# A change to a kernel

A Trainium2 kernel in raw Bass. Each change is traced through the code before it is run; then its result is given, and at the end why.

## The inputs

From the reference program:

~~~python
kernel_name = 'mk_adaln_d1_jaxref_r4_8db7de'
~~~

The reference program's inputs, by name, type and shape:

~~~text
L0_attn_in_features: float32 [8, 512, 256]
L0_attn_q_proj_weight: float32 [256, 256]
L0_attn_k_proj_weight: float32 [256, 256]
L0_attn_v_proj_weight: float32 [256, 256]
L0_attn_o_proj_weight: float32 [256, 256]
L0_ffn_ln_g: float32 [256]
L0_ffn_ln_b: float32 [256]
L0_ffn_wq: float32 [256, 256]
L0_ffn_wk: float32 [256, 256]
L0_ffn_wv: float32 [256, 256]
L0_ffn_wo: float32 [256, 256]
L0_ffn_gate_w: float32 [8, 256]
L0_ffn_w1: float32 [8, 256, 1024]
L0_ffn_b1: float32 [8, 1024]
L0_ffn_w2: float32 [8, 1024, 256]
L0_ffn_b2: float32 [8, 256]
L0_c: float32 [8, 256]
L0_wmod: float32 [256, 1536]
~~~

## The kernel

This version passes the check below. Parts that the changes do not touch are left out, as marked.

~~~python
from contextlib import ExitStack
import numpy as np
import concourse.bass as bass
from concourse import mybir
F32 = mybir.dt.float32
BF16 = mybir.dt.bfloat16
I32 = mybir.dt.int32
ALU = mybir.AluOpType
ACT = mybir.ActivationFunctionType
AX_X = mybir.AxisListType.X
P = 128
LN_EPS = 1e-5
GATE_MIN = 0.25
NEWTON = 3
GUESS_STEPS = 3
# ... lines 16 to 21 stand in the diff
M_PARTS = 3
SLICES = 8
# ... lines 24 to 26 left out
BLANK_SLICES = ((3, 7), (6, 7))
TILES = 2
TILE_ROWS = 64
PASSES = (2, 1)
MAX_ROW = 61
ONES_DMAS = 18
UNIT_HEADS = 8
GROUP = 4
BATCHES = 8
LOOPS = BATCHES - 2
UNITS = ((0, 1), (2, 3, 4, 5))
T_STEPS = 4
VALUES_SLOT = (3, 1)
ROWS_AFTER = 2
NORMALISE_AFTER = 3
TURN_SLOT = 1
NEWTON_PIECE = 3 + GUESS_STEPS
# ... lines 44 to 47 left out
    first = head_at(k) * TILES // GROUP * TILE_ROWS
    return slice(first, first + TILE_ROWS)
def column_of(a, g, i, k):
    per = GROUP // TILES
    return (g % (UNIT_HEADS // GROUP) * PASSES[a] + i) * per + head_at(k) % per
PIECES = {"ffn_sum": 2, "expert_in": 2, "expert_out": 4}
# ... lines 54 to 82 stand in the diff
                    else:
# ... lines 84 to 112 stand in the diff
def place_at(plan, ats, items):
    for at, item in zip(ats, items, strict=True):
        plan.setdefault(at, []).extend(in_pieces(*item) if item[0] in PIECES else [item])
def steps_of_attention(off, a):
    return [(off, a, s) for s in range(T_STEPS * HEADS[a] // GROUP)]
def layernorm_items(off, n):
    return [("layernorm", off, n, piece) for piece in range(LN_PIECES)]
def place_norm(plan, ats, off, n):
    place_at(plan, ats, layernorm_items(off, n))
def features_items(off, n):
    return [("to_features", off, n, c) for c in range(2)]
def v_items(a, off):
    return [("v", off, a, t) for t in range(T_STEPS)]
def qk_items(a, off):
    return [("qk", off, a, t, oc, half) for t in range(2) for oc in range(2) for half in range(2)]
def out_items(off):
    return [("attention_out", off, t) for t in range(T_STEPS)]
def place_experts(plan, off, at):
# ... lines 131 to 133 left out
    for j, start in ((0, at + 4 * SLOTS), (1, at + 8 * SLOTS)):
# ... lines 135 to 142 left out
        if j == 0:
            items.append(("load_expert_in", off, 1))
        place_at(plan, (start + 2, start + 2 * SLOTS), [("expert_out", off, j, k) for k in range(2)])
# ... lines 146 to 178 stand in the diff
    place(beside, 7, [("bias_part", 0, 0), ("bias_columns", 0)])
    place_at(beside, (11, 13), [("head_features", 1, 0, 0), ("head_features", 1, 0, 1)])
# ... lines 181 to 198 left out
    place(beside, n1 + 36, [("stacks", 1, 3)])
    place_experts(beside, 0, n1 + 15)
# ... lines 201 to 208 stand in the diff
    place_at(beside, (11, 13), [("head_features", 1, 0, 0), ("head_features", 1, 0, 1)])
    place_at(beside, (15, 17, 19, 23), out_items(1))
# ... lines 211 to 218 left out
    for u, at in zip(UNITS[1], (88, 103, 135, 167), strict=True):
# ... lines 220 to 222 left out
    place(beside, n1 + 48, [("load_gate", 1), ("load_expert_in", 1, 0), ("load_expert_out", 1, 0)])
# ... lines 224 to 232 stand in the diff
        return ["scores%d" % ((GROUP * item[3] + item[4]) % 3)]
# ... lines 234 to 242 left out
BANKS = ("scores0", "scores1", "scores2", "max0", "max1", "max2", "out", "side")
# ... lines 244 to 247 left out
        count = dict.fromkeys(BANKS, 0)
        unfinished = set()
        assert len(set(items)) == len(items)
        for item in items:
# ... lines 252 to 266 left out
        for bank in BANKS:
            begun[bank] += turns * count[bank]
    return fills, per_loop
def build(nc, x, wq1, wk1, wv1, wo1, ln_g, ln_b, wq2, wk2, wv2, wo2, w1, b1, w2, b2, c, wmod, out):
    _, S, D = x.shape
    E, _, F = w1.shape
    T = S // P
    C = D // P
    FT = F // P
# ... lines 276 to 279 left out
    q_dram = [nc.dram_tensor("q_parts0", (2, SLICES, D, S), BF16, kind="Internal").ap(),
              nc.dram_tensor("q_parts1", (2, C, SLICES, P, S), BF16, kind="Internal").ap()]
    k_dram = [nc.dram_tensor("k_parts0", (2, SLICES, D, S), BF16, kind="Internal").ap(),
              nc.dram_tensor("k_parts1", (2, C, SLICES, P, S), BF16, kind="Internal").ap()]
    mod_dram = nc.dram_tensor("mod_rows", (BATCHES, 4 * D), F32, kind="Internal").ap()
    with ExitStack() as ctx:
# ... lines 286 to 289 left out
        def sem(name):
            return ctx.enter_context(nc.semaphore(name))
        region = {b: psum("bank_" + b, [P, 512])[:, :] for b in BANKS}
        outb, side = region["out"], region["side"]
        ident = sb("ident", [P, P])
        causal = sb("causal", [P, S])
        zeros = sb("zeros", [P, P], BF16)
        q_stack = [sb("q_stack%d" % n, [P, UNIT_HEADS, S], BF16) for n in range(3)]
        k_stack = [sb("k_stack%d" % n, [P, UNIT_HEADS, S], BF16) for n in range(3)]
        probs = [sb("probs%d" % n, [P, GROUP, S]) for n in range(2)]
        v_tile = [sb("v_tile%d" % a, [P, T, HEADS[a], WIDTH[a] + 1]) for a in range(2)]
        w_qkv = [[sb("w%s%d" % (n, a), [P, C, D]) for n in "qkv"] for a in range(2)]
        w_o = [sb("wo%d" % a, [P, C, D]) for a in range(2)]
# ... lines 303 to 307 left out
        x1 = sb("x1", [P, T, D])
        x_res = sb("x_res", [P, T, D])
        normed = [sb("normed%d" % n, [P, T, D]) for n in range(2)]
        ffn_x = normed[1]
        ffn_xT_next = sb("ffn_xT_next", [P, C, S])
        ffn_xT = sb("ffn_xT", [P, C, S])
        act_T = sb("act_T", [P, C, S])
        parts = [sb("parts%s" % n, [P, 3, C, S], BF16) for n in "qk"]
# ... lines 316 to 327 left out
        mod_bc = sb("mod_bc", [P, 3, D])
        gb_bc = sb("gb_bc", [P, D])
        b2_bc = sb("b2_bc", [P, 2, D])
        mod_T = sb("mod_T", [P, 2 * C, BATCHES])
        mod_cur = sb("mod_cur", [P, 2 * C])
        b1_T = sb("b1_T", [P, E * FT])
        b1_cur = sb("b1_cur", [P, 2, FT])
        lng_T = sb("lng_T", [P, C])
        lnb_T = sb("lnb_T", [P, C])
        stats = sb("stats", [P, 3, T, 6])
        mean_var = sb("mean_var", [P, 3, T, 2])
        rstd = sb("rstd", [P, 3, T])
        root = sb("root", [P, 3, 2, T])
        c_T = sb("c_T", [P, C, BATCHES])
        silu = sb("silu", [P, 3, C, BATCHES])
# ... lines 343 to 345 left out
        mod_row = hidden_T[0:BATCHES, 0:4, :]
# ... lines 347 to 351 left out
        stage_w = [stage(w_in, C * D * i, (C, D)) for i in range(4)]
        stage_w2 = [stage(w_out, C * D * i, (C, D)) for i in range(2)]
        stage_b1 = stage(w_out, 2 * C * D, (1, P))[:, 0, :]
        stage_mod = probs[0][:, :, :].rearrange("p a s -> p (a s)")[:, 0:C * 768].rearrange("p (c n) -> p c n", c=C)
        stage_mod2 = probs[1][:, :, :].rearrange("p a s -> p (a s)")[:, 0:C * 768].rearrange("p (c n) -> p c n", c=C)
        filled = {b: sem("filled_" + b) for b in BANKS}
# ... lines 358 to 371 stand in the diff
        ones_in = sem("ones_in")
# ... lines 373 to 377 left out
        x_kept = sem("x_kept")
# ... lines 379 to 382 left out
        normed_made = [sem("normed_made%d" % n) for n in range(3)]
# ... lines 384 to 386 left out
        parts_stored = [sem("parts_stored%d" % a) for a in range(2)]
        stack_loaded = [sem("stack_loaded%d" % u) for u in range(6)]
# ... lines 389 to 394 left out
        ffn_scaled = sem("ffn_scaled")
        ffn_x_made = sem("ffn_x_made")
# ... lines 397 to 399 left out
        w_out_loaded = sem("w_out_loaded")
# ... lines 401 to 406 stand in the diff
            if value > 0:
# ... lines 408 to 416 stand in the diff
                             if i[0] not in PIECES or i[-1] == PIECES[i[0]] - 1]
                for turn in range(LOOPS if name == "loop" else 1):
                    for item in items:
                        if item[0] in share:
                            fs = [(bank, turn * per_loop[bank] + n) for bank, n in filled_by(name, item)]
                            share[item[0]](item[1] + turn + (LOOPS if name == "after" else 0), fs, *item[2:])
# ... lines 423 to 426 left out
        def buffer_of(u, b):
            if (b == 0 and u < 2 or b == BATCHES - 1 and u >= 2):
                return (u + 1) % 3
            return u % 3
# ... lines 431 to 444 left out
        def unit_of(a, h):
            return UNITS[a][h // UNIT_HEADS]
# ... lines 447 to 452 stand in the diff
            for j in range(2):
                sp.sem_inc(y_stored[j], 1)
            sp.sem_inc(y_made, 1)
            def load_x(b, f):
                wait(sp, normed_made[0], T * b)
                sp.dma_start(x_in[:, :, :], x[b].rearrange("(t p) d -> p t d", p=P)).then_inc(x_loaded, 16)
            def load_residual(b, f):
                wait(sp, x1_made, T * b)
# ... lines 461 to 466 stand in the diff
                wait(sp, y_made, 2 * b + 1)
                sp.dma_start(gb_bc[:, :], mod_dram[b, 3 * D:4 * D].partition_broadcast(P)).then_inc(gate_loaded, 16)
                for j in range(2):
                    sp.dma_start(b2_bc[:, j, :], b2[(b * 2 + j) % E].partition_broadcast(P)).then_inc(gate_loaded, 16)
            hidden_fill = {}
            def expert_in(b, f, j, n):
# ... lines 473 to 478 stand in the diff
                    bank, _ = hidden_fill[0]
                    wait(sp, filled[bank], number(hidden_fill[0]) + 1)
# ... lines 481 to 486 stand in the diff
                if half == 0:
                    return
                wait(sp, split_made[a], 8 * b + 2 * (2 * t + oc) + 2)
                dram = (q_dram, k_dram)[t][a][b % 2]
                dst = dram[:, oc * P:(oc + 1) * P, :] if a == 0 else dram[oc]
                dst = dst.rearrange("i p s -> p i s")
                for at, (part, n, again) in zip(FIRST_SLICES[a], (Q_COPIES, K_COPIES)[t], strict=True):
                    src = parts[t][:, part:part + 1, oc, :].broadcast_to([P, n, S]) if again else parts[t][:, part:part + n, oc, :]
# ... lines 495 to 517 stand in the diff
                per, at = GROUP // TILES, column_of(a, g, PASSES[a] - 1, 0)
                wait(sp, max_split[a], 4 * groups * b + 4 * g + 4)
                for m in range(M_PARTS):
                    dst = q_stack[buffer_of(u, b)][MAX_ROW + m:P:TILE_ROWS, at:at + per, :]
                    sp.dma_start(dst.rearrange("p h (q t) -> p (h q) t", t=P), max_parts[:, g % 2, m, :]).then_inc(max_stored[a][g % 2], 16)
            def expert_out(b, f, j, k):
                if k == 0:
                    return
# ... lines 526 to 544 stand in the diff
                for i in range(2):
# ... lines 546 to 548 left out
                for oc in range(C):
                    dst = q_dram[1][n, oc, BLANK_SLICES[1][0]:SLICES].rearrange("i p s -> p i s")
                    sp.dma_start(dst, blank[:, 0:2, :]).then_inc(ones_in, 16)
            for n in range(3):
                for t in range(TILES):
# ... lines 554 to 568 stand in the diff
        def _(pool):
            pool.memset(ident[:, :], 0.0).then_inc(const_made, 1)
# ... lines 571 to 614 left out
            def scores(b, f, a, s, k):
# ... lines 616 to 621 left out
                pool.affine_select(out=tile, in_=tile, compare_op=ALU.is_ge, fill=0.0, base=0,
# ... lines 623 to 629 stand in the diff
                    pool.tensor_tensor(ffn_x[:, t, :], ffn_x[:, t, :], mod_bc[:, 2, :], ALU.add).then_inc(ffn_x_made, 1)
            def attention_out(b, f, t):
# ... lines 632 to 656 left out
            def newton_step(b, n, part):
# ... lines 658 to 665 left out
                elif part % 4 == 2:
                    ins = pool.tensor_scalar(t, t, 1.5, None, ALU.add)
# ... lines 668 to 680 stand in the diff
                if t == 0 and oc == 0 and half == 0:
                    other, count = previous(a, b)
                    wait(act, parts_stored[other], 16 * copies * count)
# ... lines 684 to 692 left out
            def to_features(b, f, n, cc):
                if n == 0:
                    return
                (bank, _), = f
                wait(act, filled[bank], number(f[0]) + 1)
# ... lines 698 to 703 stand in the diff
                q0 = (s % T) * P if CAUSAL[a] else 0
# ... lines 705 to 745 left out
            def bias_columns(b, f):
                for j in range(2):
                    e = (b * 2 + j) % E
                    nc.scalar.activation(b1_cur[:, j, :], b1_T[:, e * FT:(e + 1) * FT], ACT.Copy).then_inc(b1_made, 1)
            def keep_v(b, f):
                wait(act, values_done[1], steps_of[1] * b)
                nc.scalar.activation(v_tile[1][:, :, :, 0:WIDTH[1]], v_next[:, :, :, :], ACT.Copy).then_inc(v_kept, 1)
            def ffn_sum(b, f, mc):
                sum_fill[0] = f[0]
            sum_fill = {}
            def keep_x(b, f):
                if sum_fill:
# ... lines 758 to 802 stand in the diff
            def to_features(b, f, n, cc):
# ... lines 804 to 967 left out
            def expert_out(b, f, j, k, part):
# ... lines 969 to 974 left out
                for ft in range(2 * part, 2 * part + 2):
                    ins = pe.matmul(region[bank][:, 0:D], hidden_T[:, ft, k * P:(k + 1) * P],
# ... lines 977 to 990 stand in the diff
                    wait(dve, rstd_made[n], ROOT_STEPS * b + part)
# ... lines 992 to 995 left out
# ... lines 996 to 1001 stand in the diff
# ... lines 1002 to 1017 left out
                elif piece > NEWTON_PIECE:
                    half = piece - NEWTON_PIECE - 1
# ... lines 1020 to 1025 stand in the diff
            def to_features(b, f, n, cc):
# ... lines 1027 to 1094 left out
            def expert_out(b, f, j, k):
                (bank, _), = f
                wait(dve, filled[bank], number(f[0]) + 1)
# ... lines 1098 to 1136 stand in the diff
            dve.wait_ge(gate_step, 7)
# ... lines 1138 to 1154 stand in the diff
_OUTS = [((8, 512, 256), "float32")]
def kernel(**inputs):
# ... lines 1157 to 1160 left out
    for name in _INS:
        a = np.ascontiguousarray(inputs[name])
        arrays[f"in_{name}_dram"] = a
        args.append(nc.dram_tensor(f"in_{name}_dram", a.shape, mybir.dt.from_np(a.dtype), kind="ExternalInput").ap())
    for i, (shape, dtype) in enumerate(_OUTS):
        dt = mybir.dt.from_np(np.dtype(dtype))
        args.append(nc.dram_tensor(f"out_{i}_dram", shape, dt, kind="ExternalOutput").ap())
# ... lines 1168 to 1170 left out
~~~

## The check

Each version is built for the chip and then run in the instruction-level simulator with its race detector on. The run must end, and the outputs must be finite and agree with the reference within bounds. A version can fail by a data race, a semaphore race, a deadlock, NaN or inf, wrong values, a read of memory that it has not written, or a refusal by the build. The simulator fills memory that was never written with NaN and refuses most reads of bytes that still belong to an earlier tile.

## Change 1, to the kernel above

~~~diff
--- before.py
+++ after.py
@@ -16,6 +16,7 @@
 ROOT_STEPS = GUESS_STEPS + 1 + 4 * NEWTON
 MASKED = -1e30
 LEAD = 8
+FIRST_LEAD = 7
 HEADS = (16, 32)
 WIDTH = (16, 8)
 CAUSAL = (True, False)
@@ -54,29 +55,37 @@
 SLOTS = GROUP
 def in_pieces(*item):
     return [(*item, part) for part in range(PIECES[item[0]])]
-def attention(main, lead, beside, handed=(), hand_on=None):
+def one_each(steps):
+    return [(step,) for step in steps]
+def attention(main, lead, beside, handed=(), hand_on=None, rows_after=(ROWS_AFTER, ROWS_AFTER), sooner={}):
     out, waiting = [], {}
     for at, item in handed:
         waiting.setdefault(at, []).append(item)
+    def later(at, item):
+        at = sooner.get(item, at)
+        if at is not None:
+            waiting.setdefault(at, []).append(item)
     count = max(len(main), len(lead))
     early = set()
     for p in range(count):
-        for half in (range(2), range(2, SLOTS)):
-            for k in half:
-                if p < len(main):
+        steps = lead[p] if p < len(lead) else ()
+        for h, half in enumerate((range(2), range(2, SLOTS))):
+            if p < len(main):
+                for k in half:
                     out.append(("scores", *main[p], k))
-            for k in half:
-                if p < len(lead) and k not in early:
-                    out.append(("maxima", *lead[p], k))
-                early.discard(k)
+            if len(steps) == 2:
+                out += [("maxima", *steps[h], k) for k in range(GROUP)]
+            elif steps:
+                out += [("maxima", *steps[0], k) for k in half if k not in early]
+            early.difference_update(half)
             ready = [item for k in half for item in waiting.pop((p, k), [])]
             out += sorted(ready, key=lambda item: item[0] != "values")
             for k in half:
                 for item in beside.pop(p * SLOTS + k, []):
                     if item[0] == "maxima_early":
-                        if p + 1 < len(lead):
+                        if p + 1 < len(lead) and lead[p + 1]:
                             early.add(item[1])
-                            out.append(("maxima", *lead[p + 1], item[1]))
+                            out.append(("maxima", *lead[p + 1][0], item[1]))
                     elif item[0] == "values_early":
                         early.add("values")
                         out.append(("values", *main[p]))
@@ -84,29 +93,28 @@
                         out.append(item)
         if p < len(main):
             off, a, s = main[p]
-            at = (p + 1, VALUES_SLOT[a])
             if "values" in early:
                 early.discard("values")
             else:
-                waiting.setdefault(at, []).append(("values", *main[p]))
+                later((p + 1, VALUES_SLOT[a]), ("values", *main[p]))
             if s % T_STEPS == T_STEPS - 1:
                 half = p * 2 + 2 + VALUES_SLOT[a] // 2 + 1
-                waiting.setdefault((half // 2, half % 2 * 2 + 1), []).append(("sums_out", *main[p]))
-        if p < len(main):
-            off, a, s = main[p]
-            if s % T_STEPS == T_STEPS - 1:
-                waiting.setdefault((p + NORMALISE_AFTER, TURN_SLOT), []).append(("normalise", off, a, s // T_STEPS))
-        if p < len(lead) and lead[p][2] % GROUP == GROUP - 1:
-            waiting.setdefault((p + ROWS_AFTER, TURN_SLOT), []).append(("max_rows", lead[p][0], lead[p][1], lead[p][2] // GROUP))
+                later((half // 2, half % 2 * 2 + 1), ("sums_out", *main[p]))
+                later((p + NORMALISE_AFTER, TURN_SLOT), ("normalise", off, a, s // T_STEPS))
+        for off, a, s in steps:
+            if s % GROUP == GROUP - 1:
+                later((p + rows_after[a], TURN_SLOT), ("max_rows", off, a, s // GROUP))
     for p, k in sorted(waiting):
         if hand_on is None:
             out += waiting[p, k]
         else:
-            hand_on += [((p - count, k), (i[0], i[1] - 1, *i[2:])) for i in waiting[p, k]]
+            hand_on += [((p - count, k), i) for i in waiting[p, k]]
     for slot in sorted(beside):
         assert slot >= count * SLOTS
         out += [item for item in beside[slot] if not item[0].endswith("_early")]
     return out
+def turn_on(handed):
+    return sorted((at, (i[0], i[1] - 1, *i[2:])) for at, i in handed)
 def place(plan, at, items, every=1):
     for n, item in enumerate(items):
         plan.setdefault(at + n * every, []).append(item)
@@ -146,33 +154,51 @@
         if j == 0:
             plan[start + 2 * SLOTS].append(("load_expert_out", off, 1))
 def sections():
-    start = [("load_x", 0), *layernorm_items(0, 0)]
-    before = [("load_mod", 0), *features_items(0, 0), ("load_x", 1)]
-    before += v_items(0, 0) + qk_items(0, 0)
-    before += [("stacks", 0, 0), ("stacks", 0, 1), *layernorm_items(1, 0), *features_items(1, 0),
-               ("load_residual", 0), ("load_gate", 0)]
-    ahead = steps_of_attention(0, 0) + steps_of_attention(1, 0)
-    before += attention([], ahead[:LEAD], {})
+    norm = layernorm_items(0, 0)
+    start = [("load_x", 0), *norm[:NEWTON_PIECE + 1]]
+    norm_1, qk_0 = layernorm_items(1, 0), qk_items(0, 0)
+    first = [*norm[NEWTON_PIECE + 1:], ("load_x", 1), *features_items(0, 0)]
+    for n, item in enumerate(qk_0):
+        first.append(item)
+        if n == 7:
+            first.append(("stacks", 0, 0))
+        first += norm_1[n - 3:n - 2] if 3 <= n < 7 else norm_1[4:NEWTON_PIECE + 1] if n == 7 else []
+    second = v_items(0, 0)
+    before = [("stacks", 0, 1)]
     beside = {}
-    place_at(beside, range(1, 17, 2), qk_items(0, 1))
+    place(beside, 1, norm_1[NEWTON_PIECE + 1:])
+    place_at(beside, (5, 7), features_items(1, 0))
+    place(beside, 8, [("load_residual", 0), ("load_mod", 0)])
+    place_at(beside, (17, 21, 25), qk_items(0, 1)[:3])
+    ahead = one_each(steps_of_attention(0, 0) + steps_of_attention(1, 0))
+    early = []
+    before += attention([], ahead[:FIRST_LEAD], beside, hand_on=early, sooner={("max_rows", 0, 0, 0): (4, 1)})
+    beside = {}
+    place_at(beside, (1, 5, 9, 13, 17), qk_items(0, 1)[3:])
     place(beside, 18, [("stacks", 1, 0)])
-    place(beside, 36, [("stacks", 1, 1)])
+    place(beside, 38, [("stacks", 1, 1)])
     place_at(beside, (67, 67, 69, 69), v_items(0, 1))
-    place(beside, 76, [("head_features", 0, 0, 0), ("head_features", 0, 0, 1)])
-    place_at(beside, (78, 78, 80, 80), out_items(0))
-    place(beside, 82, [("load_residual", 1)])
-    place_norm(beside, (82, 82, 83, 83, 83, 83, 83, 84, 85), 0, 1)
-    place(beside, 86, [("ffn_input", 0, 0), ("ffn_input", 0, 1), ("load_mod", 1)])
-    place(beside, 93, features_items(0, 1))
-    place_norm(beside, (89, 89, 90, 90, 90, 90, 90, 91, 92), 0, 2)
-    place(beside, 96, features_items(0, 2))
-    place_at(beside, (98, 98, 100, 100), v_items(1, 0))
-    place_at(beside, (103, 103, 106, 106, 109, 109, 111, 111), qk_items(1, 0))
-    place(beside, 114, [("stacks", 0, 2), ("stacks", 0, 3), ("keep_v", 0), ("keep_x", 0)])
-    first = []
-    before += attention(steps_of_attention(0, 0) + steps_of_attention(1, 0), ahead[LEAD:], beside, hand_on=first)
-    before += attention([], steps_of_attention(0, 1)[:LEAD], {}, hand_on=first)
-    first = sorted((at, (i[0], i[1] + 1, *i[2:])) for at, i in first)
+    place_at(beside, (72, 72), [("head_features", 0, 0, 0), ("head_features", 0, 0, 1)])
+    place_at(beside, (75, 75, 77, 77), out_items(0))
+    place(beside, 82, [("load_residual", 1), ("load_gate", 0)])
+    place_norm(beside, (77, 79, 79, 80, 80, 80, 80, 85, 86), 0, 1)
+    place_norm(beside, (87, 88, 88, 89, 89, 89, 89, 93, 94), 0, 2)
+    place(beside, 91, [("load_mod", 1)])
+    place_at(beside, (95, 97), features_items(0, 2))
+    place_at(beside, (99, 101, 103, 105, 107, 109, 111, 113), qk_items(1, 0))
+    place(beside, 113, [("stacks", 0, 2)])
+    place_at(beside, (115, 117, 118, 119), v_items(1, 0))
+    place_at(beside, (121, 123), features_items(0, 1))
+    place(beside, 124, [("keep_v", 0), ("keep_x", 0)])
+    place(beside, 126, [("stacks", 0, 3)])
+    first_2 = steps_of_attention(0, 1)[:LEAD]
+    ahead = ahead[FIRST_LEAD:]
+    ahead += [()] * (30 - len(ahead)) + [tuple(first_2[0:2]), tuple(first_2[2:4])]
+    handed = []
+    before += attention(steps_of_attention(0, 0) + steps_of_attention(1, 0), ahead, beside, early, handed,
+                        rows_after=(1, ROWS_AFTER), sooner={("normalise", 0, 0, 3): (17, 3), ("max_rows", 0, 1, 0): None})
+    before += attention([], [tuple(first_2[4:6]), tuple(first_2[6:8])], {1: [("max_rows", 0, 1, 0)]}, hand_on=handed)
+    handed.sort()
     n1 = SLOTS * T_STEPS * HEADS[1] // GROUP
     beside = {}
     place(beside, 0, [("load_x", 2), ("load_expert_in", 0, 0), ("load_expert_out", 0, 0), ("stacks", 0, 4)])
@@ -201,8 +227,8 @@
     place(beside, n1 + 64, [("load_gate", 1)])
     ahead = steps_of_attention(0, 1)[LEAD:] + steps_of_attention(2, 0) + steps_of_attention(1, 1)[:LEAD]
     left = []
-    loop = attention(steps_of_attention(0, 1) + steps_of_attention(2, 0), ahead, beside, first, left)
-    assert first == sorted(left)
+    loop = attention(steps_of_attention(0, 1) + steps_of_attention(2, 0), one_each(ahead), beside, handed, left)
+    assert handed == turn_on(left)
     beside = {}
     place(beside, 0, [("stacks", 0, 4), ("load_expert_in", 0, 0), ("load_expert_out", 0, 0)])
     place(beside, 7, [("bias_part", 0, 0), ("bias_columns", 0)])
@@ -224,9 +250,9 @@
     place(beside, n1 + 56, [("bias_part", 1, 0), ("bias_columns", 1)])
     place_experts(beside, 1, 2 * n1 + 3)
     ahead = steps_of_attention(0, 1)[LEAD:] + steps_of_attention(1, 1)
-    after = attention(steps_of_attention(0, 1) + steps_of_attention(1, 1), ahead, beside, first)
+    after = attention(steps_of_attention(0, 1) + steps_of_attention(1, 1), one_each(ahead), beside, handed)
     after = [item for item in after if item != ("keep_x", 2)]
-    return (("start", start), ("before", before), ("loop", loop), ("after", after))
+    return (("start", start), ("first", first), ("second", second), ("before", before), ("loop", loop), ("after", after))
 def banks_of(item):
     kind = item[0]
     if kind == "scores":
@@ -358,14 +384,19 @@
         drained = {b: sem("drained_" + b) for b in BANKS}
         const_made = sem("const_made")
         small_in = sem("small_in")
+        first_in = sem("first_in")
         weights_in = sem("weights_in")
+        ffn_weights_in = sem("ffn_weights_in")
         mod_in = sem("mod_in")
+        gates_in = sem("gates_in")
+        affine_in = sem("affine_in")
         silu_step = sem("silu_step")
         silu_exp = sem("silu_exp")
         pro_filled = sem("pro_filled")
         pro_drained = sem("pro_drained")
         gate_step = sem("gate_step")
         mod_rows_made = sem("mod_rows_made")
+        mod_cols_made = sem("mod_cols_made")
         mod_stored = sem("mod_stored")
         perm_done = sem("perm_done")
         ones_made = sem("ones_made")
@@ -401,6 +432,7 @@
         b1_made = sem("b1_made")
         y_made = sem("y_made")
         y_stored = [sem("y_stored%d" % j) for j in range(2)]
+        main_names = ("before", "loop", "after")
         def number(fill):
             return fill[1]
         def wait(eng, semaphore, value):
@@ -408,9 +440,9 @@
                 eng.wait_ge(semaphore, value)
         def filled_by(name, item):
             return fills[name, item] if (name, item) in fills else fills[name, (*item, 0)]
-        def walk(eng, share, in_pieces=False, start=False):
+        def walk(eng, share, names, in_pieces=False):
             for name, items in plan:
-                if (name == "start") != start:
+                if name not in names:
                     continue
                 if not in_pieces:
                     items = [i[:-1] if i[0] in PIECES else i for i in items
@@ -447,6 +479,20 @@
         stack_dmas = [4 + 4, 4 + 4, 2 + 2, 2 + 2, 2 + 2, 2 + 2]
         copies = 4 * len(Q_COPIES)
         steps_of = [T * h // GROUP for h in HEADS]
+        def load_stack(eng, b, u, dram, stack, rows):
+            a = 0 if u in UNITS[0] else 1
+            at = u % 2 * UNIT_HEADS
+            per = GROUP // TILES
+            columns = UNIT_HEADS // TILES * PASSES[a]
+            src = dram[0][b % 2] if a == 0 else dram[1][b % 2, (u - 2) // 2]
+            src = src.rearrange("i (d h) s -> (i d) h s", d=WIDTH[a])[:, at:at + UNIT_HEADS, :]
+            src = src.rearrange("(i r) (g t k) s -> t i r g (k s)", r=TILE_ROWS, t=TILES, k=per)
+            for t in range(TILES):
+                dst = stack[buffer_of(u, b)][t * TILE_ROWS:(t + 1) * TILE_ROWS, 0:columns, :]
+                dst = dst.rearrange("r (g i k) s -> r g i (k s)", i=PASSES[a], k=per)
+                for i in range(PASSES[a]):
+                    eng.dma_start(dst[0:rows, :, i, :], src[t][i][0:rows]).then_inc(stack_loaded[u], 16)
+        products = TILE_ROWS - P // SLICES
         block = ctx.enter_context(nc.Block())
         @block.sync
         def _(sp):
@@ -461,6 +507,8 @@
                 sp.dma_start(x_again[:, :, :], x[b].rearrange("(t p) d -> p t d", p=P)).then_inc(residual_loaded, 16)
             def load_mod(b, f):
                 wait(sp, ffn_x_made, T * b)
+                if b == 0:
+                    sp.wait_ge(mod_stored, 16)
                 sp.dma_start(mod_bc[:, :, :].rearrange("p v d -> p (v d)"),
                              mod_dram[b, 0:3 * D].partition_broadcast(P)).then_inc(mod_loaded, 16)
             def load_gate(b, f):
@@ -473,6 +521,9 @@
                 hidden_fill[0] = f[0]
             def load_expert_in(b, f, j):
                 e = (b * 2 + j) % E
+                if b == 0 and j == 0:
+                    sp.wait_ge(pro_drained, 9)
+                    sp.wait_ge(perm_done, 4)
                 if j == 0:
                     wait(sp, y_made, 2 * b + 1)
                 else:
@@ -481,6 +532,9 @@
                 sp.dma_start(w_in[:, :, :], w1[e].rearrange("(c p) n -> p c n", p=P)).then_inc(w_in_loaded, 16)
             def load_expert_out(b, f, j):
                 e = (b * 2 + j) % E
+                if b == 0 and j == 0:
+                    sp.wait_ge(pro_drained, 9)
+                    sp.wait_ge(perm_done, 4)
                 wait(sp, y_made, 2 * b + j + 1)
                 sp.dma_start(w_out[:, :, :], w2[e].rearrange("(f p) n -> p f n", p=P)).then_inc(w_out_loaded, 16)
             def qk(b, f, a, t, oc, half):
@@ -495,23 +549,13 @@
                     sp.dma_start(dst[:, at:at + n, :], src).then_inc(parts_stored[a], 16)
             def stacks(b, f, u):
                 a = 0 if u in UNITS[0] else 1
-                d = WIDTH[a]
-                buf = buffer_of(u, b)
                 wait(sp, parts_stored[a], 16 * copies * (b + 1))
                 wait(sp, *buffer_free(u, b))
-                at = u % 2 * UNIT_HEADS
-                per = GROUP // TILES
-                columns = UNIT_HEADS // TILES * PASSES[a]
-                products = TILE_ROWS - P // SLICES
-                for dram, stack, rows in ((q_dram, q_stack, TILE_ROWS), (k_dram, k_stack, products)):
-                    src = dram[0][b % 2] if a == 0 else dram[1][b % 2, (u - 2) // 2]
-                    src = src.rearrange("i (d h) s -> (i d) h s", d=d)[:, at:at + UNIT_HEADS, :]
-                    src = src.rearrange("(i r) (g t k) s -> t i r g (k s)", r=TILE_ROWS, t=TILES, k=per)
-                    for t in range(TILES):
-                        dst = stack[buf][t * TILE_ROWS:(t + 1) * TILE_ROWS, 0:columns, :]
-                        dst = dst.rearrange("r (g i k) s -> r g i (k s)", i=PASSES[a], k=per)
-                        for i in range(PASSES[a]):
-                            sp.dma_start(dst[0:rows, :, i, :], src[t][i][0:rows]).then_inc(stack_loaded[u], 16)
+                if b == 0 and u == 0:
+                    sp.wait_ge(ones_in, 16 * ONES_DMAS)
+                load_stack(sp, b, u, q_dram, q_stack, TILE_ROWS)
+                if b or u:
+                    load_stack(sp, b, u, k_dram, k_stack, products)
             def max_rows(b, f, a, g):
                 groups = HEADS[a] // GROUP
                 u = unit_of(a, g * GROUP)
@@ -526,19 +570,9 @@
                 wait(sp, y_made, 2 * b + j + 2)
                 half = out[b].rearrange("(j t p) d -> j p t d", j=2, p=P)[j]
                 sp.dma_start(half, y_out[:, j, :, :]).then_inc(y_stored[j], 16)
-            walk(sp, {"load_x": load_x}, start=True)
-            with nc.allow_non_contiguous_dma("a few kilobytes"):
-                for cc in range(C):
-                    sp.dma_start(c_T[:, cc, :], c[:, cc * P:(cc + 1) * P].rearrange("b p -> p b")).then_inc(small_in, 16)
-                sp.dma_start(lng_T[:, :], ln_g.rearrange("(c p) -> p c", p=P)).then_inc(small_in, 16)
-                sp.dma_start(lnb_T[:, :], ln_b.rearrange("(c p) -> p c", p=P)).then_inc(small_in, 16)
-            sp.dma_start(stage_mod, wmod[:, 0:768].rearrange("(c p) n -> p c n", p=P)).then_inc(mod_in, 16)
-            sp.dma_start(stage_mod2, wmod[:, 768:1536].rearrange("(c p) n -> p c n", p=P)).then_inc(mod_in, 16)
-            sp.dma_start(stage_b1[0:E * FT, :], b1.rearrange("e (f p) -> (e f) p", p=P)).then_inc(weights_in, 16)
+            walk(sp, {"load_x": load_x}, ("start",))
             for i, w in enumerate((wq1, wk1, wv1, wo1)):
-                sp.dma_start(stage_w[i], w.rearrange("(c p) n -> p c n", p=P)).then_inc(weights_in, 16)
-            for w, st in ((wq2, stage_w2[0]), (wk2, stage_w2[1]), (wv2, w_qkv[1][2][:, :, :]), (wo2, w_o[1][:, :, :])):
-                sp.dma_start(st, w.rearrange("(c p) n -> p c n", p=P)).then_inc(weights_in, 16)
+                sp.dma_start(stage_w[i], w.rearrange("(c p) n -> p c n", p=P)).then_inc(first_in if i < 2 else weights_in, 16)
             sp.wait_ge(ones_made, 2)
             for n in range(2):
                 src = blank[:, 0:2, :]
@@ -554,15 +588,12 @@
                     rows = slice((t + 1) * TILE_ROWS - P // SLICES, (t + 1) * TILE_ROWS)
                     sp.dma_start(k_stack[n][rows, :, :], ones.unsqueeze(1).broadcast_to([P // SLICES, UNIT_HEADS, S]))\
                       .then_inc(ones_in, 16)
-            sp.wait_ge(mod_rows_made, 6)
+            walk(sp, {"load_x": load_x, "qk": qk, "stacks": stacks}, ("first",))
+            sp.wait_ge(mod_rows_made, 4)
             sp.dma_start(mod_dram[:, :], mod_row[:, :, :].rearrange("b v d -> b (v d)")).then_inc(mod_stored, 16)
-            sp.wait_ge(mod_stored, 16)
-            sp.wait_ge(pro_drained, 9)
-            sp.wait_ge(perm_done, 4)
-            sp.wait_ge(ones_in, 16 * ONES_DMAS)
             walk(sp, {"load_x": load_x, "load_residual": load_residual, "load_mod": load_mod, "load_gate": load_gate,
                       "load_expert_in": load_expert_in, "load_expert_out": load_expert_out, "qk": qk,
-                      "stacks": stacks, "max_rows": max_rows, "expert_in": expert_in, "expert_out": expert_out})
+                      "stacks": stacks, "max_rows": max_rows, "expert_in": expert_in, "expert_out": expert_out}, main_names)
             for j in range(2):
                 sp.wait_ge(y_stored[j], 16 * BATCHES + 1)
         @block.gpsimd
@@ -623,7 +654,7 @@
                                    pattern=[[0, GROUP], [1, P]], channel_multiplier=-1).then_inc(masked_made, 1)
             def ffn_input(b, f, half):
                 for t in range(2 * half, 2 * half + 2):
-                    wait(pool, normed_made[1], T * b + t + 1)
+                    wait(pool, normed_made[1], T * (b - 1) + t + 1)
                     pool.tensor_tensor(ffn_x[:, t, :], normed[1][:, t, :], mod_bc[:, 1, :], ALU.mult).then_inc(ffn_scaled, 1)
                 for t in range(2 * half, 2 * half + 2):
                     wait(pool, ffn_scaled, T * b + t + 1)
@@ -668,13 +699,32 @@
                 else:
                     ins = pool.tensor_tensor(y, t, y, ALU.mult)
                 ins.then_inc(rstd_made[n], 1)
-            walk(pool, {"layernorm": layernorm}, start=True)
+            walk(pool, {"layernorm": layernorm, "qk": qk}, ("start", "first"))
             walk(pool, {"layernorm": layernorm, "qk": qk, "max_rows": max_rows, "scores": scores, "ffn_input": ffn_input, "bias_part": bias_part,
-                        "attention_out": attention_out, "expert_out": expert_out})
+                        "attention_out": attention_out, "expert_out": expert_out}, main_names)
         @block.scalar
         def _(act):
-            act.wait_ge(small_in, 64)
+            with nc.allow_non_contiguous_dma("a few kilobytes"):
+                for cc in range(C):
+                    act.dma_start(c_T[:, cc, :], c[:, cc * P:(cc + 1) * P].rearrange("b p -> p b")).then_inc(small_in, 16)
+            mod_cols = wmod.rearrange("(c p) n -> p c n", p=P)
+            act.dma_start(stage_mod[:, :, 0:512], mod_cols[:, :, 0:512]).then_inc(mod_in, 16)
+            act.wait_ge(small_in, 16 * C)
             nc.scalar.activation(silu[:, 0, :, :], c_T[:, :, :], ACT.Exp, scale=-1.0).then_inc(silu_exp, 1)
+            act.dma_start(stage_mod[:, :, 512:768], mod_cols[:, :, 512:768]).then_inc(gates_in, 16)
+            act.dma_start(stage_mod2, mod_cols[:, :, 768:1536]).then_inc(gates_in, 16)
+            act.dma_start(stage_b1[0:E * FT, :], b1.rearrange("e (f p) -> (e f) p", p=P)).then_inc(ffn_weights_in, 16)
+            for w, st in ((wq2, stage_w2[0]), (wk2, stage_w2[1]), (wv2, w_qkv[1][2][:, :, :]), (wo2, w_o[1][:, :, :])):
+                act.dma_start(st, w.rearrange("(c p) n -> p c n", p=P)).then_inc(ffn_weights_in, 16)
+            def stacks(b, f, u):
+                if b or u:
+                    return
+                wait(act, parts_stored[0], 16 * copies)
+                act.wait_ge(ones_in, 16 * ONES_DMAS)
+                load_stack(act, b, u, k_dram, k_stack, products)
+                with nc.allow_non_contiguous_dma("a few kilobytes"):
+                    act.dma_start(lng_T[:, :], ln_g.rearrange("(c p) -> p c", p=P)).then_inc(affine_in, 16)
+                    act.dma_start(lnb_T[:, :], ln_b.rearrange("(c p) -> p c", p=P)).then_inc(affine_in, 16)
             def qk(b, f, a, t, oc, half):
                 (bank, n), = f
                 wait(act, filled[bank], number(f[0]) + 1)
@@ -698,6 +748,8 @@
                 if n == 1:
                     nc.scalar.activation(ffn_xT_next[:, cc, :], region[bank], ACT.Copy).then_inc(drained[bank], 1)
                 else:
+                    if b == 0 and cc == 0:
+                        act.wait_ge(affine_in, 32)
                     nc.scalar.activation(act_T[:, cc, :], region[bank], ACT.Identity, bias=lnb_T[:, cc:cc + 1],
                                          scale=lng_T[:, cc:cc + 1]).then_inc(drained[bank], 1)
             def scores(b, f, a, s, k):
@@ -758,45 +810,31 @@
                     bank, _ = sum_fill[0]
                     wait(act, drained[bank], number(sum_fill[0]) + 1)
                 nc.scalar.activation(ffn_xT[:, :, :], ffn_xT_next[:, :, :], ACT.Copy).then_inc(x_kept, 1)
+            walk(act, {"qk": qk, "stacks": stacks, "v": v}, ("first", "second"))
             walk(act, {"bias_columns": bias_columns, "keep_v": keep_v, "keep_x": keep_x, "ffn_sum": ffn_sum,
                        "qk": qk, "v": v, "to_features": to_features, "scores": scores, "sums_out": sums_out,
-                       "head_features": head_features, "expert_in": expert_in, "gelu_table": gelu_table, "gelu": gelu})
+                       "head_features": head_features, "expert_in": expert_in, "gelu_table": gelu_table, "gelu": gelu}, main_names)
         @block.tensor
         def _(pe):
             pe.wait_ge(const_made, 7)
             for k in range(4):
                 pe.matmul(outb[:, k * P:(k + 1) * P], zeros[:, :], zeros[:, :], start=True, stop=True)
-            maxb = (region["max0"], region["max1"])
-            pe.wait_ge(weights_in, 16 * 9)
-            n = 0
-            for i in range(4):
+            def turn_weight(i, bank):
                 for ic in range(C):
-                    if n >= 2:
-                        pe.wait_ge(pro_drained, n - 1)
                     for oc in range(C):
-                        ins = pe.transpose(maxb[n % 2][:, oc * P:(oc + 1) * P], stage_w[i][:, oc, ic * P:(ic + 1) * P],
+                        ins = pe.transpose(bank[:, ic * D + oc * P:ic * D + (oc + 1) * P], stage_w[i][:, oc, ic * P:(ic + 1) * P],
                                            ident[:, :])
-                    ins.then_inc(pro_filled, 1)
-                    n += 1
-            pe.wait_ge(pro_drained, n - 1)
-            pe.transpose(maxb[0][:, 0:E * FT], stage_b1[0:E * FT, :], ident[0:E * FT, 0:E * FT]).then_inc(pro_filled, 1)
-            pe.wait_ge(mod_in, 32)
+                ins.then_inc(pro_filled, 1)
+            pe.wait_ge(first_in, 32)
+            turn_weight(0, region["max0"])
+            turn_weight(1, region["max1"])
+            pe.wait_ge(mod_in, 16)
             pe.wait_ge(silu_step, 3)
-            stages = (stage_mod, stage_mod2)
-            for bank, lo, hi in ((region["scores0"], 512, 768), (region["scores1"], 768, 1280), (region["max2"], 1280, 1536)):
-                st, o = (stages[0], 0) if hi <= 768 else (stages[1], 768)
-                for cc in range(C):
-                    ins = pe.matmul(bank[0:BATCHES, 0:hi - lo], silu[:, 0, cc, :], st[:, cc, lo - o:hi - o],
-                                    start=(cc == 0), stop=(cc == C - 1))
-                ins.then_inc(pro_filled, 1)
             for k in range(2 * C):
                 for cc in range(C):
-                    ins = pe.matmul(region["side"][:, k * BATCHES:(k + 1) * BATCHES], stages[0][:, cc, k * P:(k + 1) * P],
+                    ins = pe.matmul(region["scores1"][:, k * BATCHES:(k + 1) * BATCHES], stage_mod[:, cc, k * P:(k + 1) * P],
                                     silu[:, 0, cc, :], start=(cc == 0), stop=(cc == C - 1))
             ins.then_inc(pro_filled, 1)
-            pe.wait_ge(pro_drained, 9)
-            pe.wait_ge(mod_rows_made, 6)
-            pe.wait_ge(perm_done, 4)
             def start_fill(f):
                 bank, _ = f
                 wait(pe, drained[bank], number(f))
@@ -977,14 +1015,32 @@
                                     w_out[:, ft, :], start=(ft == 0), stop=(ft == FT - 1))
                 if part == 3:
                     ins.then_inc(filled[bank], 1)
+            walk(pe, {"to_features": to_features_noted, "qk": qk}, ("first",), in_pieces=True)
+            pe.wait_ge(weights_in, 32)
+            turn_weight(2, region["max2"])
+            turn_weight(3, region["scores0"])
+            pe.wait_ge(ffn_weights_in, 16 * 5)
+            pe.transpose(region["scores2"][:, 0:E * FT], stage_b1[0:E * FT, :], ident[0:E * FT, 0:E * FT]).then_inc(pro_filled, 1)
+            pe.wait_ge(pro_drained, 6)
+            walk(pe, {"v": v}, ("second",), in_pieces=True)
+            pe.wait_ge(gates_in, 32)
+            pe.wait_ge(mod_cols_made, 2)
+            for bank, lo, hi in ((region["max0"], 512, 768), (region["max1"], 768, 1280), (region["scores1"], 1280, 1536)):
+                st, o = (stage_mod, 0) if hi <= 768 else (stage_mod2, 768)
+                for cc in range(C):
+                    ins = pe.matmul(bank[0:BATCHES, 0:hi - lo], silu[:, 0, cc, :], st[:, cc, lo - o:hi - o],
+                                    start=(cc == 0), stop=(cc == C - 1))
+                ins.then_inc(pro_filled, 1)
+            pe.wait_ge(pro_drained, 9)
+            pe.wait_ge(mod_rows_made, 4)
+            pe.wait_ge(perm_done, 4)
             walk(pe, {"to_features": to_features_noted, "qk": qk, "v": v, "maxima": maxima,
                       "max_rows": max_rows, "scores": scores, "values": values, "normalise": normalise_noted,
                       "head_features": head_features, "attention_out": attention_out, "ffn_sum": ffn_sum,
-                      "expert_in": expert_in, "expert_out": expert_out}, in_pieces=True)
+                      "expert_in": expert_in, "expert_out": expert_out}, main_names, in_pieces=True)
         @block.vector
         def _(dve):
             v = nc.vector
-            maxb = (region["max0"], region["max1"])
             def first_guess(b, n, part):
                 a, y, t = root[:, n, 0, :], rstd[:, n, :], root[:, n, 1, :]
                 if part:
@@ -996,6 +1052,14 @@
                 else:
                     ins = v.tensor_scalar(y.bitcast(I32), t.bitcast(I32), -1.0, float(0x5F3759DF), ALU.mult, ALU.add)
                 ins.then_inc(rstd_made[n], 1)
+            def scale_and_modulate(half):
+                for t in range(2 * half, 2 * half + 2):
+                    v.scalar_tensor_tensor(out=ffn_x[:, t, :], in0=x1[:, t, :], scalar=mean_var[:, 1, t, 0:1],
+                                           in1=mod_bc[:, 1, :], op0=ALU.subtract, op1=ALU.mult).then_inc(ffn_scaled, 1)
+                for t in range(2 * half, 2 * half + 2):
+                    wait(dve, ffn_scaled, t + 1)
+                    v.scalar_tensor_tensor(out=ffn_x[:, t, :], in0=ffn_x[:, t, :], scalar=rstd[:, 1, t:t + 1],
+                                           in1=mod_bc[:, 2, :], op0=ALU.mult, op1=ALU.add).then_inc(ffn_x_made, 1)
             def layernorm(b, f, n, piece):
                 src = (x_in, x1, ffn_x)[n]
                 if n == 0 and piece == 0:
@@ -1020,6 +1084,9 @@
                     if half == 0:
                         wait(dve, rstd_made[n], ROOT_STEPS * (b + 1))
                     dst = normed[n % 2]
+                    if n == 1 and b == 0:
+                        scale_and_modulate(half)
+                        return
                     for t in range(2 * half, 2 * half + 2):
                         v.tensor_scalar(dst[:, t, :], src[:, t, :], mean_var[:, n, t, 0:1], rstd[:, n, t:t + 1],
                                         ALU.subtract, ALU.mult).then_inc(normed_made[n], 1)
@@ -1098,39 +1165,44 @@
                 if k == 0:
                     wait(dve, y_stored[j], 16 * b + 1)
                 v.tensor_tensor(y_out[:, j, k, :], region[bank][:, 0:D], gb_bc[:, :], ALU.mult).then_inc(drained[bank], 1)
-            walk(dve, {"layernorm": layernorm}, start=True)
+            walk(dve, {"layernorm": layernorm}, ("start",))
             dve.wait_ge(silu_exp, 1)
             v.tensor_scalar(silu[:, 1, :, :], silu[:, 0, :, :], 1.0, None, ALU.add).then_inc(silu_step, 1)
             dve.wait_ge(silu_step, 1)
             v.reciprocal(silu[:, 2, :, :], silu[:, 1, :, :]).then_inc(silu_step, 1)
             dve.wait_ge(silu_step, 2)
             v.tensor_tensor(silu[:, 0, :, :], silu[:, 2, :, :], c_T[:, :, :], ALU.mult).then_inc(silu_step, 1)
-            n = 0
-            for i in range(4):
+            d = WIDTH[0]
+            for i, bank in enumerate((region["max0"], region["max1"])):
+                dve.wait_ge(pro_filled, i + 1)
                 for ic in range(C):
-                    dve.wait_ge(pro_filled, n + 1)
-                    src = maxb[n % 2][:, 0:D]
-                    if i < 2:
-                        d = WIDTH[0]
-                        v.tensor_copy(w_qkv[0][i][:, ic, :].rearrange("p (d h) -> p h d", d=d),
-                                      src.rearrange("p (h d) -> p h d", d=d)).then_inc(pro_drained, 1)
-                    else:
-                        dst = w_qkv[0][2] if i == 2 else w_o[0]
-                        v.tensor_copy(dst[:, ic, :], src).then_inc(pro_drained, 1)
-                    n += 1
-            dve.wait_ge(pro_filled, n + 1)
-            v.tensor_copy(b1_T[:, :], maxb[0][:, 0:E * FT]).then_inc(pro_drained, 1)
+                    v.tensor_copy(w_qkv[0][i][:, ic, :].rearrange("p (d h) -> p h d", d=d),
+                                  bank[:, ic * D:(ic + 1) * D].rearrange("p (h d) -> p h d", d=d)).then_inc(pro_drained, 1)
+            dve.wait_ge(pro_filled, 3)
+            cols = region["scores1"][:, 0:2 * C * BATCHES].rearrange("p (k b) -> p k b", b=BATCHES)
+            v.tensor_copy(mod_T[:, 0:C, :], cols[:, 0:C, :]).then_inc(mod_cols_made, 1)
+            v.tensor_scalar(mod_T[:, C:2 * C, :], cols[:, C:2 * C, :], 1.0, None, ALU.add).then_inc(mod_cols_made, 1)
+            dve.wait_ge(mod_cols_made, 2)
+            walk(dve, {"layernorm": layernorm, "to_features": to_features, "qk": qk}, ("first",))
+            for i, bank, dst in ((2, region["max2"], w_qkv[0][2]), (3, region["scores0"], w_o[0])):
+                dve.wait_ge(pro_filled, i + 2)
+                for ic in range(C):
+                    v.tensor_copy(dst[:, ic, :], bank[:, ic * D:(ic + 1) * D]).then_inc(pro_drained, 1)
+            dve.wait_ge(pro_filled, 6)
+            v.tensor_copy(b1_T[:, :], region["scores2"][:, 0:E * FT]).then_inc(pro_drained, 1)
+            dve.wait_ge(ffn_weights_in, 16 * 5)
             d = WIDTH[1]
             for t in range(2):
                 for ic in range(C):
                     v.tensor_copy(w_qkv[1][t][:, ic, :].rearrange("p (c d h) -> p c h d", c=C, d=d),
                                   stage_w2[t][:, ic, :].rearrange("p (c h d) -> p c h d", c=C, d=d)).then_inc(perm_done, 1)
-            dve.wait_ge(pro_filled, n + 4)
-            for k, src in ((0, region["scores0"][0:BATCHES, 0:D]), (1, region["max2"][0:BATCHES, 0:D])):
+            dve.wait_ge(pro_filled, 9)
+            gates = ((0, region["max0"][0:BATCHES, 0:D]), (1, region["scores1"][0:BATCHES, 0:D]))
+            for k, src in gates:
                 v.tensor_scalar(gate_tmp[:, k, 0, :], src, 0.0, 2.0, ALU.is_ge, ALU.mult).then_inc(gate_step, 1)
                 v.tensor_scalar(gate_tmp[:, k, 1, :], src, -1.0, None, ALU.mult).then_inc(gate_step, 1)
             dve.wait_ge(gate_step, 4)
-            for k, src in ((0, region["scores0"][0:BATCHES, 0:D]), (1, region["max2"][0:BATCHES, 0:D])):
+            for k, src in gates:
                 v.tensor_tensor(gate_tmp[:, k, 1, :], src, gate_tmp[:, k, 1, :], ALU.max).then_inc(gate_step, 1)
             dve.wait_ge(gate_step, 6)
             v.tensor_scalar(gate_tmp[:, :, 1, :], gate_tmp[:, :, 1, :], GATE_MIN, None, ALU.max).then_inc(gate_step, 1)
@@ -1138,17 +1210,12 @@
             for k, row in ((0, 0), (1, 3)):
                 v.scalar_tensor_tensor(out=mod_row[:, row, :], in0=gate_tmp[:, k, 0, :], scalar=-1.0,
                                        in1=gate_tmp[:, k, 1, :], op0=ALU.add, op1=ALU.mult).then_inc(mod_rows_made, 1)
-            v.tensor_scalar(mod_row[:, 1, :], region["scores1"][0:BATCHES, D:2 * D], 1.0, None, ALU.add).then_inc(mod_rows_made, 1)
-            v.tensor_copy(mod_row[:, 2, :], region["scores1"][0:BATCHES, 0:D]).then_inc(mod_rows_made, 1)
-            dve.wait_ge(pro_filled, n + 5)
-            cols = region["side"][:, 0:2 * C * BATCHES].rearrange("p (k b) -> p k b", b=BATCHES)
-            v.tensor_copy(mod_T[:, 0:C, :], cols[:, 0:C, :]).then_inc(mod_rows_made, 1)
-            v.tensor_scalar(mod_T[:, C:2 * C, :], cols[:, C:2 * C, :], 1.0, None, ALU.add).then_inc(mod_rows_made, 1)
-            dve.wait_ge(mod_rows_made, 6)
+            v.tensor_scalar(mod_row[:, 1, :], region["max1"][0:BATCHES, D:2 * D], 1.0, None, ALU.add).then_inc(mod_rows_made, 1)
+            v.tensor_copy(mod_row[:, 2, :], region["max1"][0:BATCHES, 0:D]).then_inc(mod_rows_made, 1)
             dve.wait_ge(const_made, 7)
             walk(dve, {"layernorm": layernorm, "to_features": to_features, "qk": qk, "maxima": maxima,
                        "max_rows": max_rows, "normalise": normalise, "attention_out": attention_out,
-                       "ffn_sum": ffn_sum, "expert_out": expert_out})
+                       "ffn_sum": ffn_sum, "expert_out": expert_out}, main_names)
 _INS = ["L0_attn_in_features", "L0_attn_q_proj_weight", "L0_attn_k_proj_weight", "L0_attn_v_proj_weight",
         "L0_attn_o_proj_weight", "L0_ffn_ln_g", "L0_ffn_ln_b", "L0_ffn_wq", "L0_ffn_wk", "L0_ffn_wv", "L0_ffn_wo",
         "L0_ffn_w1", "L0_ffn_b1", "L0_ffn_w2", "L0_ffn_b2", "L0_c", "L0_wmod"]
~~~

### Trace

1. The hunks, in order.
   - `FIRST_LEAD = 7` is new, and `attention` is rewritten: tuple leads, `rows_after`, `sooner`, unshifted `hand_on`, `turn_on`.
   - `sections` gains "first" and "second" and reorders "before".
   - New semaphores: `first_in`, `ffn_weights_in`, `gates_in`, `affine_in`, `mod_cols_made`. `walk` takes names.
   - `load_stack` is factored out. Unit 0 of batch 0 loads q on SP and k on ACT.
   - SP's waits on `mod_stored`, `pro_drained`, `perm_done` and `ones_in` move into items.
   - Pool's `ffn_input` count shifts by one batch.
   - ACT issues the small, mod and FFN weight DMAs.
   - PE's prologue is split around "first" and "second", with its banks moved.
   - DVE gains `scale_and_modulate`, and its prologue is split to match.

2. DMA totals. `first_in` gets wq1 and wk1, 32, and PE waits 32. `weights_in` gets wv1 and wo1, 32, matching. `ffn_weights_in` gets b1 plus four, 80, matching `16 * 5`. `mod_in` has one DMA, 16. `gates_in` has two, 32. `affine_in` has two, 32. `small_in` now has only the `C` loads of `c_T`, 16*C. Every wait asks for a full total, so no partial DMA count can satisfy it.

3. `pro_filled` on PE: weights 0 and 1 give 1 and 2, columns 3, weights 2 and 3 give 4 and 5, b1 6, three gate fills 9. DVE waits 1, 2, then 3, then `i + 2` = 4 and 5, then 6, then 9. `pro_drained`: 2+2 from q and k, 2+2 from v and o, 1 from b1, 9 in all. PE's wait for 6 before `v` covers the two copies of `w_qkv[0][2]`. The counts agree.

4. Prologue banks. `turn_weight` writes columns up to `1*256 + 128 + 128` = 512, one full bank. max0 and max1 are reused for gates only after `pro_drained` 6, past their four drains. scores1 is reused after `mod_cols_made` 2, which both column reads raise. The gate split 512:768, 768:1280, 1280:1536 fits stages of 768 columns with offsets 0 and 768. DVE reads max0 and scores1 for the gates and max1 for rows 1 and 2, as filled. PE then waits `pro_drained` 9 and `mod_rows_made` 4 before the main walk.

5. Can the "first" walk fill a bank the prologue still holds? `start_fill` with number 0 does not wait. The bank choice for `qk`, `v` and `to_features` is left out. The prologue no longer uses `side`, and `out` gets only PE's own zero matmuls. Nothing printed shows an overlap. This remains unseen rather than shown faulty.

6. PE's `qk` in "first" reads `w_qkv[0][0]` with no direct wait on `pro_drained`. DVE makes the copies, then the features: its `to_features` items come after the copies in its stream. Does a later DVE increment cover an earlier write? The Trainium skill's PSUM page calls the VectorE queue strict FIFO and says engine-attached updates fire on completion. A DVE increment from `to_features` follows the weight copies. DVE also waits at `dve.wait_ge(mod_cols_made, 2)` between them. This is the thinnest edge of the change, because whether `qk` on PE waits on the feature drain is left out.

7. Prologue cycle check. ACT waits `small_in` from its own queue, runs Exp, then DVE raises `silu_step` to 3. PE needs that, `first_in` and `mod_in`. SP waits `ones_made` 2, then stores ones, then `load_x(1)` waits `normed_made[0]` 4. DVE raises that in "first" after Pool's Newton steps, which belong to the listed start pieces 0 to 6. ACT's `stacks` waits `parts_stored[0]`, raised by SP's `qk` stores. These need splits of fills that ACT's own `qk` items have already passed, since the item follows the eighth `qk`. No cycle appears.

8. Stack loads. SP waits `ones_in` 288 at its first stack, so later k loads on SP follow that wait. ACT waits the same total before writing k rows of unit 0. `stack_loaded[0]` gets four increments from SP and four from ACT, `4 + 4`, the same total.

9. Stages. stage_w in `w_in` and stage_w2/b1 in `w_out` are overwritten by the first expert loads, which both now wait `pro_drained` 9 and `perm_done` 4. stage_mod in `probs` is read by PE before its main walk, and the first probabilities follow a later PE scores fill. `mod_row` in `hidden_T` is stored before `load_mod(0)` passes `mod_stored` 16, and that load precedes the experts. `load_gate(0)` comes later on SP, at slot 82.

10. `scale_and_modulate` replaces Pool's `ffn_input` for batch 0. It computes (x1 - mean)*mod1, then times rstd plus mod2, the same value. `ffn_scaled` reaches 4 on DVE with waits t + 1 = 1 to 4. Pool's batch 1 asks 5 to 8. `normed_made[1]` is not raised in batch 0, so Pool's `T * (b - 1) + t + 1` fits. `ffn_x_made` still reaches 4, which frees `load_mod(1)`. That load is at slot 91, after the last pieces at 85 and 86.

11. Does DVE read `mod_bc` before it lands? No wait on `mod_loaded` is printed here, and the earlier `ffn_input` had none either. Row 0 of `mod_bc` is the attention gate, so x1 appears to depend on the loaded tile through `attention_out`. That function's lines are left out, so this is inferred. Another hidden wait on `normed_made[1]` by batch would matter too, but none is printed.

12. `act_T` order. `v` of batch 0 runs in "second", before features of batch 1 at slots 5 and 7. `v` of batch 1 runs at 67 to 69, before `features_items(0, 2)` at 95 and 97. `qk(0,1,...)` follows at 99 to 113 and `v_items(1, 0)` at 115 to 119, then `keep_v` at 124. `features_items(0, 1)` at 121 reads `ffn_x`, which later norm-2 pieces do not write, and `keep_x` follows it. ACT's affine wait sits at cc 0 of batch 0, before the first use.

13. Attention schedule. Leads: 7 + 25 = 32 steps, padded to 30, then pairs at p = 30 and 31, then two more, making eight steps. `max_rows` of group 0 runs at (4,1), after step 3's maxima at p = 3. Group 1's step 7 is at p = 0 of the next call, its rows at (1,1), and scores of step 4 at p = 4. `("max_rows", 0, 1, 0)` is dropped once and placed once.

14. The assertion. Before hands on values (0,3), sums_out (1,1), normalise (2,1), and max_rows from p = 1 at (3,1), minus 2, giving (1,1). Loop has 48 mains and 24+16+8 = 48 leads: values (48,3), sums_out (49,1), normalise (50,1), max_rows (49,1). Less 48 and one batch, they match, and both lists are sorted. Normalise of head group 3 at (17,3) follows sums_out at (17,1), ahead of head_features at slot 72, which is (18,0).

15. Weighing. No printed line fails. The riskiest new access is PE's `qk` read of `w_qkv[0]`, ordered through DVE's in-order stream. Next are the hidden `mod_loaded` and `normed_made[1]` waits. The counts, the prologue's own banks and the assertion close on printed lines. The forecast is a pass, with a data race as the likeliest alternative.

Verdict before the run: it passes the check (chance of passing: 71 in 100).

### Result

The version failed with a data race.

~~~text
RaceCondition: Single-core race (core 0)
READ(ffn_xT_next) without proper synchronization with prior op WRITE(ffn_xT_next) which is Activation instruction #190, but this READ is only synchronized with Activation instructions through #188.
Prior Instruction I-4286 : ACT Activation wait:S[filled_side]>=65 out=[dt.float32@ffn_xT_next_set+512:[[1024, 128], [1, 512]]] in=[dt.float32@bank_side_set:[[512, 128], [1, 512]], 0, 1, 0] func=ActivationFunctionType.Copy  update:S[drained_side]++1
Current Instruction I-4293 : ACT Activation out=[dt.float32@ffn_xT_set:[[1024, 128], [1, 1024]]] in=[dt.float32@ffn_xT_next_set:[[1024, 128], [1, 1024]], 0, 1, 0] func=ActivationFunctionType.Copy  update:S[x_kept]++1
~~~

## Trying a fix

The READ of `ffn_xT_next` is `keep_x`, which copies both halves to `ffn_xT`. The WRITE, Activation #190, is the ACT drain of `to_features` with n = 1 and cc = 1: its output starts at +512 and it waits `filled_side` 65, so the fill is number 64. ACT is ordered only through #188. `keep_x` waits only for the drain of an `ffn_sum` fill, and for nothing at all in batch 0, when `sum_fill` is empty. Before the change the features stood at 93 and 94 and the copy at 117, with `qk` fills between that likely carried the order. `place_at(beside, (121, 123), features_items(0, 1))` puts the second drain two slots before the copy at 125. A repair has to order the copy after that drain. Waiting inside `keep_x` keeps the new schedule and covers every batch.

~~~diff
--- before.py
+++ after.py
@@ -748,4 +748,5 @@
                 if n == 1:
                     nc.scalar.activation(ffn_xT_next[:, cc, :], region[bank], ACT.Copy).then_inc(drained[bank], 1)
+                    feature_fill[0] = f[0]
                 else:
                     if b == 0 and cc == 0:
@@ -806,5 +807,8 @@
                 sum_fill[0] = f[0]
             sum_fill = {}
+            feature_fill = {}
             def keep_x(b, f):
+                feature_bank, _ = feature_fill[0]
+                wait(act, drained[feature_bank], number(feature_fill[0]) + 1)
                 if sum_fill:
                     bank, _ = sum_fill[0]
~~~

The drain of fill 64 raises `drained_side` to 65, and `keep_x` now waits for 65. ACT issued that drain earlier, so the wait cannot deadlock. A later drain of the bank follows a PE fill that itself waits for 65, so it is ordered after the counted increments. ACT's in-order completion should cover the first half too. The remaining risk is a second fault later in the rearranged schedule, in stacks, experts or the loop. Chance of passing: 77 in 100.

The patched version passed the check.

The run confirms that a wait on the write's own drain removes the reported race and that no second fault shows in the check; it was not run on a chip. The patch cures: `keep_x` now follows the landed cc = 1 drain. It gives up issuing the copy behind an unfinished drain and keeps the new slots. Placing the features earlier again would be another place to mend, untested. That the old `qk` fills carried the order was a guess at left-out lines.

## Why change 1 failed

The deciding rule comes from the message: program order on ACT is not synchronization, so a read there needs a wait or an explicit drain that covers the write it depends on. The PE's `start_fill` gives such cover indirectly, since a fill waits for the earlier drains of its bank and ACT then waits for that fill. Before the change, features, `v` and `qk` items lay between the write and the copy, and their waits likely gave it.

Chip harm is unclear. The Trainium skill's VectorE page reports stale same-engine reads, and one case of a ScalarE accumulator output, but these are not an ACTIVATE copy of a tensor, and `keep_v` stands between.

The trace in hindsight. Step 12 went wrong. It wrote "`features_items(0, 1)` at 121 reads `ffn_x`, which later norm-2 pieces do not write, and `keep_x` follows it". It checked the source `ffn_x` and the item order, but never the wait between the write of `ffn_xT_next` and its read, and so treated issue order on ACT as completion. The `if sum_fill:` guard was there to be read, and "before" places no `ffn_sum` item.

The same step calls the norm-2 pieces "later"; they sit at 87 to 94, before 121. Step 15 ranked a data race as the likeliest alternative, but on other reads, and its "No printed line fails" was false, since the printed `keep_x` does. Step 9 put `load_gate(0)` at slot 82; as the second item of its list it is at 83, which does not change that step's conclusion. The patched version passed with both placements left as they were.

To carry over. When a schedule change moves a write and a read of one buffer on the same engine closer together, find the wait, direct or through another engine, that covers the write's own increment or that of a later compute instruction of that engine, or an explicit drain between the two, and check that any conditional wait is active in that section.
